# A change to a kernel

A Trainium2 kernel in raw Bass for eight cores. Each change is traced through the code before it is run; then its result is given, and at the end why.

## The inputs

From the reference program:

~~~python
kernel_name = 'mk_seq_postln_d1_jaxref_1024_83fb88'
def setup_inputs(seed: int = 0):
    np.random.seed(seed)
    _w = jnp.asarray
    def _L0_attn_setup():
        import jax, jax.numpy as jnp
        import numpy as np
        D_MODEL = 1024
        NUM_HEADS = 16
        HEAD_DIM = D_MODEL // NUM_HEADS
        key = jax.random.key(seed)
        ks = jax.random.split(key, 7)
        B, T, C = (4, 2048, D_MODEL)
        s = 1.0 / np.sqrt(C)
        return {'x': jax.random.normal(ks[0], (B, T, C), dtype=jnp.float32), 'ln_gamma': jnp.ones((C,), dtype=jnp.float32), 'ln_beta': jnp.zeros((C,), dtype=jnp.float32), 'w_qkv': jax.random.normal(ks[1], (C, 3 * C), dtype=jnp.float32) * s, 'b_qkv': jnp.zeros((3 * C,), dtype=jnp.float32), 'w_out': jax.random.normal(ks[2], (C, C), dtype=jnp.float32) * s, 'b_out': jnp.zeros((C,), dtype=jnp.float32)}
    _L0_attn_in = _L0_attn_setup()
    def _L0_ffn_setup():
        import jax, jax.numpy as jnp
        import numpy as np
        D_MODEL = 1024
        M = 64
        INNER = 16
        key = jax.random.key(seed)
        ks = jax.random.split(key, 9)
        def init(k, shape, fan_in):
            bound = 1.0 / np.sqrt(fan_in)
            return jax.random.uniform(k, shape, jnp.float32, -bound, bound)
        x = jax.random.normal(ks[0], (16, 4096, D_MODEL), dtype=jnp.float32)
        Win = init(ks[1], (D_MODEL, M), D_MODEL)
        bin_ = init(ks[2], (M,), D_MODEL)
        W1 = init(ks[3], (M, INNER), 1)
        b1 = init(ks[4], (M, INNER), 1)
        W2 = init(ks[5], (M, INNER), INNER)
        b2 = init(ks[6], (M,), INNER)
        Wout = init(ks[7], (M, D_MODEL), M)
        bout = init(ks[8], (D_MODEL,), M)
        return {'x': x, 'Win': Win, 'bin_': bin_, 'W1': W1, 'b1': b1, 'W2': W2, 'b2': b2, 'Wout': Wout, 'bout': bout}
    _L0_ffn_in = _L0_ffn_setup()
    _d = {
        "L0_attn_x": _L0_attn_in["x"],
        "L0_attn_ln_gamma": _L0_attn_in["ln_gamma"],
        "L0_attn_ln_beta": _L0_attn_in["ln_beta"],
        "L0_attn_w_qkv": _L0_attn_in["w_qkv"],
        "L0_attn_b_qkv": _L0_attn_in["b_qkv"],
        "L0_attn_w_out": _L0_attn_in["w_out"],
        "L0_attn_b_out": _L0_attn_in["b_out"],
        "L0_ffn_Win": _L0_ffn_in["Win"],
        "L0_ffn_bin_": _L0_ffn_in["bin_"],
        "L0_ffn_W1": _L0_ffn_in["W1"],
        "L0_ffn_b1": _L0_ffn_in["b1"],
        "L0_ffn_W2": _L0_ffn_in["W2"],
        "L0_ffn_b2": _L0_ffn_in["b2"],
        "L0_ffn_Wout": _L0_ffn_in["Wout"],
        "L0_ffn_bout": _L0_ffn_in["bout"],
    }
    _x0 = _d["L0_attn_x"]
    _d["L0_attn_x"] = jax.random.normal(jax.random.fold_in(jax.random.key(seed), 1), (4, 4096, 1024), dtype=_x0.dtype)
    del _x0
    return _d
~~~

## The kernel

This version passes the check below. Parts that the changes do not touch are left out, as marked.

~~~python
from contextlib import ExitStack
import numpy as np
import ml_dtypes
import concourse.bass as bass
import concourse.mybir as mybir
from concourse.alu_op_type import AluOpType
from concourse.bass_utils import run_bass_kernel_spmd
F32 = mybir.dt.float32
BF16 = mybir.dt.bfloat16
AF = mybir.ActivationFunctionType
AX = mybir.AxisListType
ALU = AluOpType
T_FULL = 4096
T_OWN = 2048
C = 1024
NPAIR = 8
NQT = 4
NKT = 32
NIT = NPAIR * NQT
RUN = NKT // 2
DSTEPS = 3 * RUN
PHASE2 = NPAIR * DSTEPS
TOTAL = NIT * RUN
def value_cuts(n):
    cuts, x0 = [], 0
    for i in range(n):
        w = 128 * (2 + (i + 1) * (32 - 2 * n) // n - i * (32 - 2 * n) // n)
        cuts.append((x0, w))
        x0 += w
    return cuts
CUTS = {}
for p in range(1, NPAIR):
    CUTS["Q", p] = [(320 * i, 320) for i in range(4)] + [(1280 + 256 * i, 256) for i in range(3)]
    CUTS["K", p] = [(320 * i, 320) for i in range(12)] + [(3840, 256)]
    CUTS["V", p] = value_cuts(12 if p == 1 else 13)
TAIL0 = PHASE2 - 16
RUNS = [(p, qt) for p in range(NPAIR) for qt in range(3)]
RUNS += [(p, 3) for p in reversed(range(NPAIR))]
EPS = 1e-5
MINUS_LN8 = -2.0794415416798357
def group0(n, r):
    if n >= 6:
        return 16 + (n - 6) + 2 * r
    return 3 * n + r if n < 4 else 12 + 2 * (n - 4) + r
def owner(j):
    if j % 4 == 1:
        return "a"
    return "g" if j % 2 == 0 and 4 <= j < 28 else "v"
def normalised(j):
    return sum(owner(i) == owner(j) for i in range(j + 1))
def last_of(j, who):
    return sum(owner(i) == who for i in range(j + 1))
def side_units():
    order = []
    for p in range(1, NPAIR):
        q, k, v = ([(kind, p, n) for n in range(len(CUTS[kind, p]))] for kind in "QKV")
        b = [("B", p, n) for n in range(4)]
        order += q + k[:2] + b[:1] + k[2:9] + b[1:2] + k[9:] + v[:2] + b[2:3] + v[2:3] + b[3:] + v[3:]
    return {4 * (i // 3) + 1 + i % 3: u for i, u in enumerate(order)}
def tail_units():
    rows = """O0 -- O0, O0 -- O0, O0 -- O0, O0 O0 --,
        O1 T0 T0, O1 -- O1, T0 T0 S0, H0 O1 H0, H0 O1 H0, H0 O1 H0, H0 H0 G0, F0 O1 F0,
        F0 O1 F0, F0 -- F0, F0 T1 F0, T1 T1 T1, S1 H1 H1, H1 O2 H1, H1 O2 H1, H1 O2 H1,
        G1 O2 F1, O2 F1 F1, O2 F1 F1, O2 F1 F1, O2 F1 --, T2 T2 --, -- -- T2, T2 S2 H2,
        H2 H2 H2, H2 H2 H2, H2 G2 F2, F2 F2 F2, F2 F2 F2, F2 P3 P3, P3 P3 P3, P3 P3 P3"""
    u, count = {}, {}
    for gap, row in enumerate(rows.split(",")):
        for k, name in enumerate(row.split()):
            if name == "--":
                continue
            n = count[name] = count.get(name, -1) + 1
            part = (n // 2, n % 2) if name[0] in "OFP" else (n, 0)
            u[TAIL0 + 4 * gap + 1 + k] = (name[0], int(name[1])) + part
    return u
def chore_steps():
    at = {}
    unit = {u: D for D, u in TAIL.items()}
    def ready(c):
        kind, s, tt = c
        last = tt - tt % 2 + 1
        if kind in "ab":
            return unit["O", s, tt, "ab".index(kind)]
        if kind in "cd":
            return unit["F", s, tt, "cd".index(kind)]
        if kind in "nx":
            return at.get(("b", s, last), TOTAL) + 4 if kind == "n" else at.get(("n", s, tt), TOTAL)
        if kind == "y":
            return at.get(("d", s, last), TOTAL) + 4
        return at.get(("y", s - 2, tt), TOTAL) + (7 if s == 2 else 12)
    def due(c):
        kind, s, tt = c
        if kind in "nx":
            return unit["T", s, tt, 0] - 1
        if kind == "r":
            return unit["OOOP"[s], s, tt, 0] - 1
        return ready(c) + (4 if kind in "abcd" else 6)
    todo = [(k, s, tt) for s in range(3) for tt in range(4) for k in "abnxcdy"]
    todo += [("r", s, tt) for s in (2, 3) for tt in range(4)]
    for D in range(TAIL0, TOTAL):
        if D % RUN == 0:
            continue
        now = [c for c in todo if ready(c) <= D]
        if now:
            c = min(now, key=due)
            at[c] = D
            todo.remove(c)
    return at
def unit_at(D):
    if D % 4 == 0:
        return ("Z", D // 4 - 1) if D else None
    if D >= TAIL0:
        return TAIL.get(D)
    return UNITS.get(D)
def count_misc():
    m = {}
    for n in range(2, 4):
        m["B", 0, n] = len(m)
    for D in range(TOTAL + 1):
        u = unit_at(D)
        if u and D >= TAIL0 and D % 4:
            m[u] = len(m)
        elif u:
            m[("Z", 0, u[1]) if u[0] == "Z" else u] = len(m)
    return m
def narrow_columns(u):
    return u is not None and (u[0] == "Z" or u[0] == "B" and u[2] < 3)
def heavy(D):
    return D >= TAIL0 and D % 4 != 0 and D in TAIL and TAIL[D][0] in "OSGP"
def weigh_steps():
    at, late = {}, []
    for D in range(1, TOTAL + 1):
        late += [2 * D - 2, 2 * D - 1]
        if heavy(D) and len(late) == 2 and D % 4 != 3 and not heavy(D + 1):
            continue
        at[D], late = late, []
    return at
UNITS = side_units()
TAIL = tail_units()
CHORE = chore_steps()
WEIGHED = weigh_steps()
CHORE_AT = {D: c for c, D in CHORE.items()}
MISC = count_misc()
MAXIMA = {D: u[1] for D, u in UNITS.items() if u[0] == "B" and u[2] == 3}
def build_nc():
    nc = bass.Bass("TRN2", target_bir_lowering=False)
    def IN(name, shape, dt=F32):
        return nc.dram_tensor(name, shape, dt, kind="ExternalInput").ap()
    x_hbm = IN("x", [T_FULL, C])
    wqkv = IN("wqkv", [24, 128, C])
    wout = IN("wout", [C, C])
    bout = IN("bout", [C])
    win = IN("win", [C, 64])
    rw1 = IN("rw1", [64, C])
    w2b = IN("w2b", [C, 64])
    wfo = IN("wfo", [64, C])
    bffo = IN("bffo", [C])
    ident_h = IN("ident", [128, 128], BF16)
    onesb_h = IN("onesb", [128, 128], BF16)
    identf_h = IN("identf", [128, 128])
    pack_h = IN("pack", [128, 52])
    sel_h = IN("sel", [128, 128])
    kv_hbm = nc.dram_tensor("kv", [6, 2, 128, T_FULL], BF16).ap()
    zd_hbm = nc.dram_tensor("zd", [NPAIR * NQT, 4, 512], F32).ap()
    rd_hbm = nc.dram_tensor("rd", [NPAIR * NQT, 2, 512], F32).ap()
    out_hbm = nc.dram_tensor("out", [T_OWN, C], F32, kind="ExternalOutput").ap()
    es = ExitStack()
    with es:
        def SB(name, shape, dt):
            return es.enter_context(nc.sbuf_tensor(name, shape, dt))
        def SEM(name):
            return es.enter_context(nc.semaphore(name))
        ident_sb = SB("ident_sb", [128, 128], BF16)
        onesb_sb = SB("onesb_sb", [128, 128], BF16)
        identf_sb = SB("identf_sb", [128, 128], F32)
        pack_sb = SB("pack_sb", [128, 52], F32)
        bqkvT_sb, gamT_sb, betT_sb, b1T_sb = (
            pack_sb[:, 0:24], pack_sb[:, 24:32], pack_sb[:, 32:40], pack_sb[:, 40:48])
        bin_sb, b2_sb = pack_sb[0:64, 48:49], pack_sb[0:64, 49:50]
        negB_sb = SB("negB_sb", [128, NPAIR], F32)
        attnT_sb = SB("attnT_sb", [128, NPAIR * T_OWN], BF16)
        eps_ap, mln8_ap = pack_sb[:, 50:51], pack_sb[:, 51:52]
        d_const, d_pack = SEM("d_const"), SEM("d_pack")
        d_x = [SEM(f"d_x{i}") for i in range(8)]
        d_w = [SEM("d_w0"), SEM("d_w1")]
        d_wt = SEM("d_wt")
        d_o = [SEM(f"d_o{i}") for i in range(8)]
        with ExitStack() as e1:
            def S1(name, shape, dt):
                return e1.enter_context(nc.sbuf_tensor(name, shape, dt))
            def P1(name, shape, dt):
                return e1.enter_context(nc.psum_tensor(name, shape, dt))
            def SEM1(name):
                return e1.enter_context(nc.semaphore(name))
            kT_sb = S1("kT_sb", [128, 2 * T_FULL], BF16)
            v_sb = S1("v_sb", [128, 2 * T_FULL], BF16)
            qT_sb = S1("qT_sb", [128, 2 * 1536], BF16)
            q3_sb = S1("q3_sb", [128, NPAIR * 512], BF16)
            xhq_sb = S1("xhq_sb", [128, 8 * T_FULL], BF16)
            PT_sb = S1("PT_sb", [128, 16 * 1024], BF16)
            xtile_sb = PT_sb[:].bitcast(F32)
            xh_sb = attnT_sb[:, 0:8 * C]
            sq0_sb = attnT_sb[:, 8 * C:14 * C]
            sq_sb = S1("sq_sb", [128, 2 * C], BF16)
            wq_sb = S1("wq_sb", [128, 2 * 3072], BF16)
            wout_sb = xhq_sb[:, 0:8 * C]
            u_sb = xhq_sb[:, 8 * C:24 * C].bitcast(F32)
            boutbc_sb = xhq_sb[:, 24 * C:26 * C].bitcast(F32)
            bffo_sb = xhq_sb[0:1, 26 * C:28 * C].bitcast(F32)
            x2T_sb = xhq_sb[:, 28 * C:32 * C]
            hT_sb = x2T_sb
            win_sb, w2b_sb = wq_sb[:, 2048:2560], wq_sb[:, 2560:3072]
            rw1_sb, sT_sb = wq_sb[0:64, 3072:4096], wq_sb[0:64, 5120:5632]
            wfo_sb, gT_sb = wq_sb[:, 4096:5120], wq_sb[:, 5632:6144]
            parts_sb = x2T_sb[0:1, 0:3 * C]
            stats2_sb = S1("stats2_sb", [128, 96], F32)
# ... lines 216 to 271 left out
            def utile(s, tt):
                o = (4 * (s % 2) + tt) * C
                return u_sb[:, o:o + C]
            def x2bf(tt):
                if tt < 2:
                    return wq_sb[:, tt * C:(tt + 1) * C]
                return sq_sb[:, (tt - 2) * C:(tt - 1) * C]
            def bank(b, rows=128):
                return banks_ps[0:rows, b * 512:b * 512 + 512]
            def q_of(p, n):
                if n == 3:
                    return q3_sb[:, p * 512:p * 512 + 512]
                o = (p % 2) * 1536 + n * 512
                return qT_sb[:, o:o + 512]
            def q_part(p, x0, w):
                if x0 >= 1536:
                    return q_of(p, 3)[:, x0 - 1536:x0 - 1536 + w]
                return qT_sb[:, (p % 2) * 1536 + x0:(p % 2) * 1536 + x0 + w]
            def kv_buf(p):
                return (p % 2) * T_FULL
            def wq(p, r, kc, lo, hi):
                o = (p % 2) * 3072 + r * 1024 + kc * 128
                return wq_sb[:, o + lo:o + hi]
            def xhT(kc, lo, hi):
                return xhq_sb[:, kc * T_FULL + lo:kc * T_FULL + hi]
            def xt_block(u, k):
                o = (u % 3) * 2048 + k * 512
                return tp_ps[:, o:o + 512]
            with nc.Block() as block:
# ... lines 301 to 330 left out
                        if tt < 3:
                            y.wait_ge(a_out, tt + 1)
                        else:
                            y.wait_ge(v_out, 13)
                        y.dma_start(out=out_hbm[1536 + 128 * tt:1664 + 128 * tt, :],
                                    in_=utile(3, tt)).then_inc(d_last[tt], 16)
                    for b in range(8):
                        y.wait_ge(d_o[b], 32 if b < 4 else 16)
                    for tt in range(4):
                        y.wait_ge(d_last[tt], 16)
                @block.gpsimd
                def _(g):
                    def weights(p):
                        for r, m in enumerate((8 + p, 16 + p, p)):
                            o = (p % 2) * 3072 + r * 1024
                            g.dma_start(out=wq_sb[:, o:o + 1024],
                                        in_=wqkv[m]).then_inc(d_w[p % 2], 16)
                    def spill(p):
                        kb = kv_buf(p)
                        for r, src in enumerate((kT_sb, v_sb)):
                            g.dma_start(out=kv_hbm[p, r], in_=src[:, kb:kb + T_FULL]
                                        ).then_inc(d_sp[p % 2], 16)
                    def normalise(j):
                        s8 = j % 8
                        g.wait_ge(a_rstd, j // 2 + 1)
                        if j >= 8:
                            g.wait_ge(t_xt, 2 * (j // 4) - 2)
                        g.tensor_scalar(
                            xh_sb[:, s8 * C:(s8 + 1) * C], xtile_sb[:, s8 * C:(s8 + 1) * C],
                            mv_sb[:, 2 * s8:2 * s8 + 1], rstd_sb[:, s8:s8 + 1],
                            op0=ALU.subtract, op1=ALU.mult).then_inc(g_xh)
                    weights(0)
                    for j in range(32):
                        if owner(j) == "g":
                            normalise(j)
                    g.wait_ge(v_xh, normalised(27))
                    weights(1)
                    g.wait_ge(a_g0, 19)
                    g.wait_ge(v_v0, 1)
                    spill(0)
                    for p in range(2, NPAIR):
                        if p == 2:
                            g.wait_ge(t_g0, 20)
                        else:
                            g.wait_ge(t_m, MISC["V", p - 2, len(CUTS["V", p - 2]) - 1] + 1)
                        weights(p)
                        if p - 1 < 6:
                            g.wait_ge(v_m, MISC["V", p - 1, len(CUTS["V", p - 1]) - 1] + 1)
                            spill(p - 1)
                    def residual(s, tt):
                        b = 4 * (s % 2) + tt
                        if s >= 2:
                            g.wait_ge(d_o[b], 16)
                        row0 = s * 512 + tt * 128
                        g.dma_start(out=utile(s, tt), in_=x_hbm[row0:row0 + 128, :]
                                    ).then_inc(d_r[b], 16)
                    def restore(p):
                        kb = kv_buf(p)
                        g.wait_ge(d_sp[p % 2], 32 * (p // 2 + 1))
                        g.wait_ge(t_pv, 24 + 6 - p)
                        g.dma_start(out=kT_sb[:, kb:kb + T_FULL], in_=kv_hbm[p, 0]
                                    ).then_inc(d_kv[p % 2], 16)
                        g.dma_start(out=v_sb[:, kb:kb + T_FULL], in_=kv_hbm[p, 1]
                                    ).then_inc(d_vv[p % 2], 16)
                    def store(s, tt):
                        row0 = s * 512 + tt * 128
                        g.wait_ge(v_out, 4 * s + tt + 1)
                        g.dma_start(out=out_hbm[row0:row0 + 128, :], in_=utile(s, tt)
                                    ).then_inc(d_o[4 * (s % 2) + tt], 16)
                    g.wait_ge(t_m, MISC["V", 7, len(CUTS["V", 7]) - 1] + 1)
                    g.dma_start(out=bffo_sb, in_=bffo[None, :]).then_inc(d_bf, 16)
                    g.wait_ge(d_z[3], 32 * 21)
                    g.dma_start(out=wout_sb.rearrange("p (kc m) -> p kc m", kc=8),
                                in_=wout.rearrange("(kc p) m -> p kc m", p=128)
                                ).then_inc(d_wt, 16)
                    g.dma_start(out=boutbc_sb, in_=bout.partition_broadcast(128)
                                ).then_inc(d_bo, 16)
                    for tt in range(4):
                        residual(0, tt)
                    for dst, src in (
                            (win_sb.rearrange("p (kc m) -> p kc m", kc=8),
                             win.rearrange("(kc p) m -> p kc m", p=128)),
                            (rw1_sb, rw1),
                            (w2b_sb.rearrange("p (kc m) -> p kc m", kc=8),
                             w2b.rearrange("(kc p) m -> p kc m", p=128)),
                            (wfo_sb[0:64, :], wfo)):
                        g.dma_start(out=dst, in_=src).then_inc(d_wt, 16)
                    g.wait_ge(v_bf, 5)
                    for k in range(3):
                        g.dma_start(out=wfo_sb[64 + k:65 + k, :],
                                    in_=parts_sb[:, k * C:(k + 1) * C]).then_inc(d_wt, 16)
                    g.wait_ge(d_z[3], 32 * 22)
                    for tt in range(4):
                        residual(1, tt)
                    restore(5)
                    restore(4)
                    for tt in range(2):
                        store(0, tt)
                        residual(2, tt)
                    restore(3)
                    for tt in range(2, 4):
                        store(0, tt)
                        residual(2, tt)
                    restore(2)
                    store(1, 0)
                    restore(1)
                    residual(3, 0)
                    store(1, 1)
                    residual(3, 1)
                    for tt in range(2, 4):
                        store(1, tt)
                        residual(3, tt)
                    restore(0)
                    for tt in range(4):
                        store(2, tt)
                @block.vector
                def _(v):
                    def stats(j):
                        xt = xtile_sb[:, (j % 8) * C:(j % 8 + 1) * C]
                        o = (j % 2) * 12
                        v.wait_ge(d_x[j % 8], 16 * (j // 8 + 1))
                        if j >= 2:
                            v.wait_ge(v_stats, j - 1)
                        v.bn_stats(stats_sb[:, o:o + 6], xt[:, 0:512])
                        v.bn_stats(stats_sb[:, o + 6:o + 12], xt[:, 512:1024]).then_inc(v_bn)
                    def aggregate(j):
                        if j >= 8:
                            v.wait_ge(a_rstd, (j - 8) // 2 + 1)
                            v.wait_ge(a_xh, last_of(j - 8, "a"))
                            if j >= 12:
                                v.wait_ge(g_xh, last_of(j - 8, "g"))
                        v.wait_ge(v_bn, j + 1)
                        v.bn_aggr(mv_sb[:, 2 * (j % 8):2 * (j % 8) + 2],
                                  stats_sb[:, (j % 2) * 12:(j % 2) * 12 + 12]).then_inc(v_stats)
                        if j % 4 == 1:
                            v.wait_ge(v_stats, j + 1)
                            v.tensor_scalar(nmean_sb[:, j // 4 % 2:j // 4 % 2 + 1],
                                            mv_sb[:, 2 * (j % 8):2 * (j % 8) + 1], -1.0, None,
                                            op0=ALU.mult, op1=ALU.bypass).then_inc(v_nm)
                    def normalise(j):
                        s8 = j % 8
                        v.wait_ge(a_rstd, j // 2 + 1)
                        if j >= 8:
                            v.wait_ge(t_xt, 2 * (j // 4) - 2)
                        v.tensor_scalar(
                            xh_sb[:, s8 * C:(s8 + 1) * C], xtile_sb[:, s8 * C:(s8 + 1) * C],
                            mv_sb[:, 2 * s8:2 * s8 + 1], rstd_sb[:, s8:s8 + 1],
                            op0=ALU.subtract, op1=ALU.mult).then_inc(v_xh)
                    def squares0(o, src, group):
                        w = src.shape[-1]
                        v.wait_ge(a_g0, group + 1)
                        v.tensor_tensor(sq0_sb[:, o:o + w], src, src, op=ALU.mult).then_inc(v_sq)
                    def scale_shift(n):
                        if n == 0:
                            v.wait_ge(d_pack, 16)
                        v.wait_ge(t_xt, 2 * n + 2)
                        for kc in range(4, 8):
                            ins = v.tensor_scalar(xhT(kc, n * 512, n * 512 + 512),
                                                  xt_block(2 * n + 1, kc - 4),
                                                  gamT_sb[:, kc:kc + 1], betT_sb[:, kc:kc + 1],
                                                  op0=ALU.mult, op1=ALU.add)
                        ins.then_inc(v_xt)
                    for j in range(35):
                        if j < 32:
                            stats(j)
                        if j >= 3 and owner(j - 3) == "v":
                            normalise(j - 3)
                        if j >= 8 and j % 4 == 0:
                            scale_shift((j - 8) // 4)
                        if j < 32:
                            aggregate(j)
                    squares0(0, qT_sb[:, 0:1536], group0(2, 2))
                    squares0(1536, q3_sb[:, 0:512], group0(3, 2))
                    squares0(2048, kT_sb[:, 0:2048], group0(3, 0))
                    scale_shift(7)
                    squares0(4096, kT_sb[:, 2048:3584], group0(6, 0))
                    squares0(5632, kT_sb[:, 3584:4096], group0(7, 0))
                    def squares(p, ci):
                        kb, qb = kv_buf(p), (p % 2) * 1536
                        if ci == 0:
                            v.wait_ge(v_m, MISC["Q", p, 6] + 1)
                            qs = qT_sb[:, qb:qb + 1536]
                            v.tensor_tensor(sq_sb[:, 0:1536], qs, qs, op=ALU.mult)
                            dst, src = sq_sb[:, 1536:2048], q_of(p, 3)
                        else:
                            v.wait_ge(v_m, MISC["K", p, 6 * ci] + 1)
                            v.wait_ge(t_m, MISC["B", p, ci - 1] + 1)
                            dst = sq_sb[:]
                            src = kT_sb[:, kb + 2048 * (ci - 1):kb + 2048 * ci]
                        v.tensor_tensor(dst, src, src, op=ALU.mult).then_inc(v_sq)
                    def bound(p, ci):
                        m = MISC["B", p, ci]
                        v.wait_ge(t_m, m + 1)
                        if ci < 3:
                            if p == 0:
                                v.tensor_reduce(nm_sb[:, 0:1], misc_ps[:, 0:16],
                                                axis=AX.X, op=ALU.max)
                                v.tensor_reduce(nm_sb[:, 1:2], misc_ps[:, 16:48],
                                                axis=AX.X, op=ALU.max).then_inc(v_m)
                                v.wait_ge(v_m, m + 1)
                            else:
                                v.tensor_reduce(nm_sb[:, ci:ci + 1], misc_ps,
                                                axis=AX.X, op=ALU.max).then_inc(v_m)
                                if ci < 2:
                                    return
                                v.wait_ge(v_m, m + 1)
                                v.tensor_tensor(nm_sb[:, 1:2], nm_sb[:, 1:2], nm_sb[:, 2:3],
                                                op=ALU.max).then_inc(v_bd)
                                v.wait_ge(v_bd, p)
                            v.wait_ge(d_const, 48)
                            for h in range(2):
                                ins = v.tensor_scalar(
                                    nmb_sb[:, 128 * h:128 * h + 128], onesb_sb[:],
                                    nm_sb[:, h:h + 1], None, op0=ALU.mult, op1=ALU.bypass)
                            ins.then_inc(v_nmb)
                        else:
                            v.tensor_reduce(
                                nm_sb[:, 4:6],
                                misc_ps[:, 0:256].rearrange("p (h c) -> p h c", h=2),
                                axis=AX.X, op=ALU.max).then_inc(v_m)
                    def negB(p):
                        v.wait_ge(a_bd, 3 * p + 3)
                        v.tensor_scalar(negB_sb[:, p:p + 1], nm_sb[:, 9:10], -1.0, -1.0,
                                        op0=ALU.mult, op1=ALU.add).then_inc(v_negB)
                    def read_unit(u):
                        kind, p, n = u
                        if kind == "B":
                            bound(p, n)
                            return
                        x0, w = CUTS[kind, p][n]
                        o, ps = kv_buf(p) + x0, misc_ps[:, 0:w]
                        v.wait_ge(t_m, MISC[kind, p, n] + 1)
                        if kind == "K" and n == 0 and p >= 2:
                            v.wait_ge(d_sp[p % 2], 32 * (p // 2))
                        if kind == "V":
                            v.tensor_copy(v_sb[:, o:o + w], ps).then_inc(v_m)
                        elif kind == "K":
                            v.tensor_scalar(kT_sb[:, o:o + w], ps, bqkvT_sb[:, 8 + p:9 + p],
                                            None, op0=ALU.add, op1=ALU.bypass).then_inc(v_m)
                            if n in (6, 12):
                                squares(p, n // 6)
                        else:
                            v.tensor_scalar(q_part(p, x0, w), ps, bqkvT_sb[:, p:p + 1],
                                            None, op0=ALU.add, op1=ALU.bypass).then_inc(v_m)
                            if n == 6:
                                squares(p, 0)
                    def read_sums(b):
                        it, k = b // 4, b % 4
                        za = zacc_sb[:, (it % 2) * 512:(it % 2) * 512 + 512]
                        v.wait_ge(t_m, MISC["Z", 0, b] + 1)
                        if k == 0:
                            if it >= 2:
                                v.wait_ge(d_z[0], 16 * (it - 1))
                            v.tensor_copy(za, misc_ps).then_inc(v_m)
                        else:
                            v.wait_ge(v_m, MISC["Z", 0, b - 1] + 1)
                            v.tensor_tensor(za, misc_ps, za, op=ALU.add).then_inc(v_m)
                        if k == 3:
                            v.wait_ge(v_m, MISC["Z", 0, b] + 1)
                            v.engine_nop().then_inc(v_z)
                    def pv_out(it):
                        v.wait_ge(t_pv, it + 1)
                        v.tensor_copy(pvs_sb[:, (it % 2) * 512:(it % 2) * 512 + 512],
                                      pv_ps).then_inc(v_pv)
                    def reciprocals(it):
                        zc = zc_sb[:].rearrange("p (h e j) -> p h e j", h=2, e=2)
                        v.wait_ge(d_z[1], 16 * (it + 1))
                        if it >= 1:
                            v.wait_ge(d_z[2], 16 * it)
                        zr = zr_sb[:].rearrange("p (h j) -> p h j", h=2)
                        v.tensor_tensor(zr, zc[:, :, 0, :], zc[:, :, 1, :],
                                        op=ALU.add).then_inc(v_za)
                        v.wait_ge(v_za, 2 * it + 1)
                        v.reciprocal(zr_sb[:], zr_sb[:]).then_inc(v_zr)
                    def finish(it):
                        p, qt = RUNS[it]
                        pvs = pvs_sb[:, (it % 2) * 512:(it % 2) * 512 + 512]
                        o = p * T_OWN + qt * 512
                        v.wait_ge(d_z[3], 32 * (it + 1))
                        v.wait_ge(v_pv, it + 1)
                        v.tensor_tensor(pvs, pvs, zb_sb[:], op=ALU.mult).then_inc(v_za)
                        v.wait_ge(v_za, 2 * it + 2)
                        v.tensor_scalar(attnT_sb[:, o:o + 512], pvs, bqkvT_sb[:, 16 + p:17 + p],
                                        None, op0=ALU.add, op1=ALU.bypass).then_inc(v_fin)
                    for ci in range(2, 4):
                        bound(0, ci)
                    negB(0)
                    v.wait_ge(t_g0, 20)
                    v.tensor_copy(v_sb[:, 7 * 512:8 * 512], late_ps[1]).then_inc(v_v0)
                    def split_bias(k):
                        part = parts_sb[:, (k // 2) * C:(k // 2 + 1) * C]
                        if k == 0:
                            v.wait_ge(t_m, MISC["V", 7, len(CUTS["V", 7]) - 1] + 1)
                            v.memset(wfo_sb[64:128, :], 0.0)
                            v.memset(gT_sb[64:128, :], 0.0)
                            v.wait_ge(d_bf, 16)
                        else:
                            v.wait_ge(v_bf, k)
                        if k % 2 == 0:
                            v.tensor_copy(part, bffo_sb).then_inc(v_bf)
                        else:
                            v.tensor_tensor(bffo_sb, bffo_sb, part,
                                            op=ALU.subtract).then_inc(v_bf)
                    def x_plus_bias(s, tt):
                        ut = utile(s, tt)
                        v.wait_ge(d_bo, 16)
                        v.wait_ge(d_r[4 * (s % 2) + tt], 16 * (1 + s // 2))
                        v.scalar_tensor_tensor(ut, ut, 2.0, boutbc_sb, op0=ALU.mult,
                                               op1=ALU.add).then_inc(v_xr)
                    def half_stats(s, tt, h, st, m0):
                        n = 4 * s + tt
                        o = (m0 // 4 + tt) * 12 + 6 * h
                        if n >= 4:
                            v.wait_ge(st, n - 3)
                        return v.bn_stats(stats2_sb[:, o:o + 6],
                                          utile(s, tt)[:, h * 512:h * 512 + 512])
                    def join_stats(s, tt, st, m0):
                        n = 4 * s + tt
                        o, m = (m0 // 4 + tt) * 12, m0 + 2 * (n % 8)
                        v.bn_aggr(mv2_sb[:, m:m + 2], stats2_sb[:, o:o + 12]).then_inc(st)
                    def tile_stats(s, tt, bn, st, m0):
                        n = 4 * s + tt
                        half_stats(s, tt, 0, st, m0)
                        half_stats(s, tt, 1, st, m0).then_inc(bn)
                        v.wait_ge(bn, n + 1)
                        join_stats(s, tt, st, m0)
                        v.wait_ge(st, n + 1)
                    def scaled(dst, s, tt, m0):
                        n = 4 * s + tt
                        m, r = m0 + 2 * (n % 8), m0 // 2 + n % 8
                        return v.tensor_scalar(
                            dst, utile(s, tt), mv2_sb[:, m:m + 1], rstd2_sb[:, r:r + 1],
                            op0=ALU.subtract, op1=ALU.mult)
                    def chore(c):
                        kind, s, tt = c
                        n = 4 * s + tt
                        if kind == "a":
                            v.wait_ge(v_m, MISC["O", s, tt, 0] + 1)
                            half_stats(s, tt, 0, v_st1, 0)
                        elif kind == "b":
                            v.wait_ge(v_m, MISC["O", s, tt, 1] + 1)
                            half_stats(s, tt, 1, v_st1, 0).then_inc(v_bn1)
                            v.wait_ge(v_bn1, n + 1)
                            join_stats(s, tt, v_st1, 0)
                        elif kind == "n":
                            v.wait_ge(a_rs1, n // 2 + 1)
                            if s >= 1:
                                v.wait_ge(t_m, MISC["T", s - 1, tt, 0] + 1)
                            scaled(x2bf(tt), s, tt, 0)
                        elif kind == "x":
                            scaled(utile(s, tt), s, tt, 0).then_inc(v_x2)
                        elif kind == "c":
                            v.wait_ge(v_m, MISC["F", s, tt, 0] + 1)
                            half_stats(s, tt, 0, v_st2, 16)
                        elif kind == "d":
                            v.wait_ge(v_m, MISC["F", s, tt, 1] + 1)
                            half_stats(s, tt, 1, v_st2, 16).then_inc(v_bn2)
                            v.wait_ge(v_bn2, n + 1)
                            join_stats(s, tt, v_st2, 16)
                        elif kind == "y":
                            v.wait_ge(a_rs2, n // 2 + 1)
                            scaled(utile(s, tt), s, tt, 16).then_inc(v_out)
                        else:
                            x_plus_bias(s, tt)
                    def read_tail(u):
                        kind, s, tt, nh = u
                        v.wait_ge(t_m, MISC[u] + 1)
                        uh = utile(s, tt)[:, nh * 512:nh * 512 + 512] if kind in "OFP" else None
                        if kind in "OP":
                            v.wait_ge(v_xr, 4 * s + tt + 1)
                            v.tensor_tensor(uh, misc_ps, uh, op=ALU.add).then_inc(v_m)
                        elif kind == "T":
                            v.tensor_copy(x2T_sb.rearrange("p (kc t) -> p kc t", kc=8)[
                                              :, :, tt * 128:tt * 128 + 128],
                                          misc_ps.bitcast(BF16).rearrange(
                                              "p (kc t) -> p kc t", kc=8)).then_inc(v_m)
                        elif kind == "S":
                            v.tensor_scalar(sT_sb, misc_ps[0:64, :], bin_sb, None,
                                            op0=ALU.add, op1=ALU.bypass).then_inc(v_m)
                        elif kind == "H":
                            v.tensor_scalar(hT_sb[:, tt * 512:tt * 512 + 512], misc_ps,
                                            b1T_sb[:, tt:tt + 1], 0.0,
                                            op0=ALU.add, op1=ALU.max).then_inc(v_m)
                        elif kind == "G":
                            v.tensor_scalar(gT_sb[0:64, :], misc_ps[0:64, :], b2_sb, None,
                                            op0=ALU.add, op1=ALU.bypass).then_inc(v_m)
                        else:
                            v.wait_ge(v_x2, 4 * s + tt + 1)
                            v.tensor_tensor(uh, misc_ps, uh, op=ALU.add).then_inc(v_m)
                    for D in range(TOTAL):
                        u = unit_at(D)
                        if u and u[0] == "Z":
                            read_sums(u[1])
                            if D % RUN == 0:
                                pv_out(D // RUN - 1)
                        elif u and D < TAIL0:
                            read_unit(u)
                        elif u:
                            read_tail(u)
                        if D in CHORE_AT:
                            chore(CHORE_AT[D])
                        if TAIL0 - 14 <= D < TAIL0 - 9:
                            split_bias(D - (TAIL0 - 14))
                        if D == TAIL0 - 9:
                            v.memset(gT_sb[64:67, :], 1.0)
                        if TAIL0 - 4 <= D < TAIL0:
                            x_plus_bias(0, D - (TAIL0 - 4))
                        if PHASE2 - 6 <= D < PHASE2 - 2:
                            x_plus_bias(1, D - (PHASE2 - 6))
                        late = D // RUN == 22
                        if D >= RUN and D % RUN == (10 if late else 8):
                            reciprocals(D // RUN - 1)
                        if D >= RUN and D % RUN == (15 if late else 14):
                            finish(D // RUN - 1)
                        if D - 4 in MAXIMA:
                            negB(MAXIMA[D - 4])
                    read_sums(TOTAL // 4 - 1)
                    pv_out(NIT - 1)
                    for h in range(2):
                        pvs = pvs_sb[:, 512 + 256 * h:768 + 256 * h]
                        v.wait_ge(a_rz, h + 1)
                        v.wait_ge(v_pv, NIT)
                        v.tensor_tensor(pvs, pvs, zb_sb[:, 256 * h:256 * h + 256],
                                        op=ALU.mult).then_inc(v_za)
                        v.wait_ge(v_za, 2 * NIT - 1 + h)
# ... lines 756 to 758 left out
                    def scaled_mean(tt, m0, nmr):
                        m, r = m0 + 2 * (4 + tt), m0 // 2 + 4 + tt
                        v.tensor_scalar(nmr_sb[:, m0 // 4 + tt:m0 // 4 + tt + 1],
                                        mv2_sb[:, m:m + 1], rstd2_sb[:, r:r + 1], -1.0,
                                        op0=ALU.mult, op1=ALU.mult).then_inc(nmr)
# ... lines 764 to 797 left out
                def _(s):
# ... lines 799 to 815 left out
                    def evac0(n, r):
                        g = group0(n, r)
                        s.wait_ge(t_g0, g + 1)
                        if r == 1:
                            s.copy(out=v_sb[:, n * 512:n * 512 + 512],
                                   in_=late_ps[0] if g == 18 else bank0[g % 2]).then_inc(a_g0)
                        else:
                            s.activation(out=q_of(0, n) if r else kT_sb[:, n * 512:n * 512 + 512],
                                         in_=bank0[g % 2], func=AF.Identity,
                                         bias=bqkvT_sb[:, 8 - 4 * r:9 - 4 * r]).then_inc(a_g0)
                    def scale_shift(n):
                        s.wait_ge(t_xt, 2 * n + 1)
                        for kc in range(4):
                            ins = s.activation(out=xhT(kc, n * 512, n * 512 + 512),
                                               in_=xt_block(2 * n, kc), func=AF.Identity,
                                               scale=gamT_sb[:, kc:kc + 1],
                                               bias=betT_sb[:, kc:kc + 1])
                        ins.then_inc(a_xt)
# ... lines 834 to 847 left out
                    def slab(n):
                        if n < 8:
                            rstd(4 * n)
                            normalise(4 * n + 1)
                        if n >= 1:
                            scale_shift(n - 1)
                        if n < 8:
                            rstd(4 * n + 2)
# ... lines 856 to 866 left out
                    def bound(p):
                        s.wait_ge(v_m, MISC["B", p, 3] + 1)
                        if p >= 1:
                            s.wait_ge(v_negB, p)
                        s.activation(out=nm_sb[:, 6:8], in_=nm_sb[:, 4:6],
                                     func=AF.Ln, bias=0.0).then_inc(a_bd)
                        s.wait_ge(a_bd, 3 * p + 1)
                        s.activation(out=nm_sb[:, 8:9], in_=nm_sb[:, 7:8], func=AF.Identity,
                                     scale=0.5, bias=mln8_ap).then_inc(a_bd)
                        s.wait_ge(a_bd, 3 * p + 2)
                        s.activation(out=nm_sb[:, 9:10], in_=nm_sb[:, 6:7], func=AF.Exp,
                                     scale=0.5, bias=nm_sb[:, 8:9]).then_inc(a_bd)
                    bound(0)
                    def rstd_tail(n, w, m0, st, ln, rs, count):
                        m = m0 + 2 * (n % 8)
                        r = rstd2_sb[:, m0 // 2 + n % 8:m0 // 2 + n % 8 + w]
                        var = mv2_sb[:, m:m + 2 * w].rearrange(
                            "p (t two) -> p two t", two=2)[:, 1, :]
                        s.wait_ge(st, n + w)
                        if n >= 8:
                            s.wait_ge(v_out if m0 else v_x2, n + w - 8)
                        s.activation(out=r, in_=var, func=AF.Ln, bias=eps_ap).then_inc(ln)
                        s.wait_ge(ln, count)
                        s.activation(out=r, in_=r, func=AF.Exp, scale=-0.5).then_inc(rs)
                    for i in range(NIT * NKT):
# ... lines 892 to 894 left out
                        if i >= 16 and i % 8 == 0:
                            s.wait_ge(t_m, MISC["Z", 0, i // 8 - 2] + 1)
                        s.wait_ge(t_s, i + 1)
                        s.activation(
# ... lines 899 to 902 left out
                        D = i // 2
# ... lines 904 to 911 left out
                    def small_half(h):
                        s.wait_ge(t_sT, h + 1)
                        s.activation(out=sT_sb[:, 256 * h:256 * h + 256],
                                     in_=bank(1 + 2 * h, 64)[:, 0:256], func=AF.Identity,
                                     bias=bin_sb).then_inc(a_sT)
                    def transposed(tt):
                        s.wait_ge(t_x2T, tt + 1)
                        s.copy(out=x2T_sb.rearrange("p (kc t) -> p kc t", kc=8)[
                                   :, :, tt * 128:tt * 128 + 128],
                               in_=bank(2 * tt).bitcast(BF16).rearrange(
                                   "p (kc t) -> p kc t", kc=8)).then_inc(a_x2T)
# ... lines 923 to 958 left out
                def _(t):
                    t.wait_ge(d_const, 48)
                    def k_or_q(ps, p, r, x0):
                        for kc in range(8):
                            for h in range(2):
                                ins = t.matmul(ps[64 * h:64 * h + 64, :],
                                               wq(p, r, kc, 64 * h, 64 * h + 64),
                                               xhT(kc, x0, x0 + ps.shape[-1]),
                                               start=kc == 0, stop=kc == 7,
                                               skip_group_check=True)
                        return ins
                    def values(ps, p, x0):
                        for blk in range(ps.shape[-1] // 128):
                            o = x0 + blk * 128
                            for kc in range(8):
                                for h in range(2):
                                    ins = t.matmul(
                                        ps[64 * h:64 * h + 64, blk * 128:blk * 128 + 128],
                                        xhT(kc, o + 64 * h, o + 64 * h + 64),
                                        wq(p, 1, kc, 0, 128), start=kc == 0, stop=kc == 7,
                                        skip_group_check=True)
                        return ins
# ... lines 981 to 1022 left out
                    def bound(p, ci):
                        m = MISC["B", p, ci]
                        if m >= 1:
                            t.wait_ge(v_m, m)
# ... lines 1027 to 1046 left out
                    def unit(u):
                        kind, p, n = u
                        if kind == "B":
                            bound(p, n)
                            return
                        x0, w = CUTS[kind, p][n]
                        t.wait_ge(v_m, MISC[kind, p, n])
                        if kind == "Q" and n == 0:
                            t.wait_ge(d_w[p % 2], 48 * (p // 2 + 1))
# ... lines 1056 to 1060 left out
                    def sums(b):
                        m = MISC["Z", 0, b]
                        t.wait_ge(v_m, m)
                        for j in range(4):
                            for g in range(4):
                                i = 8 * b + 2 * j + g % 2
                                o = (i % 16) * 1024 + (g // 2) * 512
                                ins = t.matmul(misc_ps[32 * g:32 * g + 32, :], onesb_sb[:, 0:32],
                                               PT_sb[:, o:o + 512], start=j == 0, stop=j == 3,
                                               skip_group_check=True)
                        ins.then_inc(t_m)
                    def scores(i):
# ... lines 1073 to 1079 left out
                        if kt == 0 and qt == 0 and p >= 1:
                            t.wait_ge(v_m, MISC["K", p, 12] + 1)
                        if kt == 0 and qt == 3 and p < 6:
                            t.wait_ge(d_kv[p % 2], 16 * ((7 - p) // 2))
# ... lines 1084 to 1087 left out
                    def weigh(i, narrow):
# ... lines 1089 to 1092 left out
                        if qt == 0 and p >= 1:
                            for n, (x0, w) in enumerate(CUTS["V", p]):
                                if x0 == kt * 128:
                                    t.wait_ge(v_m, MISC["V", p, n] + 1)
                        if a and qt == 3 and p < 6:
                            t.wait_ge(d_vv[p % 2], 16 * ((7 - p) // 2))
# ... lines 1099 to 1112 left out
                    def project_out(ps, s, tt, nh, kcs):
                        row0 = s * 512 + tt * 128
                        for kc in kcs:
                            for h in range(0, 128, 64):
                                o = kc * T_OWN + row0 + h
                                ins = t.matmul(
                                    ps[h:h + 64, :], attnT_sb[:, o:o + 64],
                                    wout_sb[:, kc * 1024 + nh * 512:kc * 1024 + nh * 512 + 512],
                                    start=kc == kcs[0], stop=kc == kcs[-1],
                                    skip_group_check=True)
                        return ins
                    def transposed(ps, tt):
                        for kc in range(8):
                            ins = t.transpose(ps.bitcast(BF16)[:, kc * 128:kc * 128 + 128],
                                              x2bf(tt)[:, kc * 128:kc * 128 + 128], ident_sb[:])
                        return ins
                    def transposed_halves(ps, tt):
                        for kc in range(8):
                            for h in range(0, 128, 64):
                                o = kc * 128 + h
                                ins = t.transpose(
                                    ps.bitcast(BF16)[h:h + 64, kc * 128:kc * 128 + 128],
                                    x2bf(tt)[:, o:o + 64], ident_sb[:])
                        return ins
                    def part_out(b, kc):
                        row0 = 1536 + b // 2 * 128
                        return t.matmul(
                            bank(b), attnT_sb[:, kc * T_OWN + row0:kc * T_OWN + row0 + 128],
                            wout_sb[:, kc * 1024 + b % 2 * 512:kc * 1024 + b % 2 * 512 + 512],
                            start=kc == 1, stop=kc == 0, skip_group_check=True)
                    def small_in(ps, x0):
                        for kc in range(8):
                            o = kc * 512 + x0
                            ins = t.matmul(ps, win_sb[:, kc * 64:kc * 64 + 64],
                                           x2T_sb[:, o:o + ps.shape[-1]],
                                           start=kc == 0, stop=kc == 7, skip_group_check=True)
                        return ins
                    def small_out(ps, js):
                        for j in js:
                            ins = t.matmul(ps, w2b_sb[:, j * 64:j * 64 + 64],
                                           hT_sb[:, j * 512:j * 512 + 512],
                                           start=j == 0, stop=j == 7, skip_group_check=True)
                        return ins
                    def hidden(ps, j):
                        return t.matmul(ps, rw1_sb[:, j * 128:j * 128 + 128], sT_sb,
                                        start=True, stop=True, skip_group_check=True)
                    def ffn_out(ps, tt, nh):
                        return t.matmul(ps, gT_sb[:, tt * 128:tt * 128 + 128],
                                        wfo_sb[:, nh * 512:nh * 512 + 512],
                                        start=True, stop=True, skip_group_check=True)
                    def ffn_out_halves(ps, tt, nh):
                        for h in range(0, 128, 64):
                            o = tt * 128 + h
                            ins = t.matmul(ps[h:h + 64, :], gT_sb[:, o:o + 64],
                                           wfo_sb[:, nh * 512:nh * 512 + 512],
                                           start=True, stop=True, skip_group_check=True)
                        return ins
                    def tail_unit(u):
                        kind, s, tt, nh = u
                        t.wait_ge(v_m, MISC[u])
                        if kind == "O":
                            if s + tt + nh == 0:
# ... lines 1175 to 1202 left out
                    for D in range(TOTAL + 1):
# ... lines 1204 to 1218 left out
                        elif u:
                            tail_unit(u)
                        for i in WEIGHED.get(D, ()):
                            weigh(i, narrow_columns(u))
                    t.wait_ge(a_exp, NIT * NKT)
# ... lines 1224 to 1264 left out
_NC_CACHE = {}
def kernel(**inputs):
# ... lines 1267 to 1283 left out
    M, INNER = 64, 16
# ... lines 1285 to 1329 left out
~~~

## The check

Each version is built for the chip and then run in the instruction-level simulator with its race detector on. The run must end, and the outputs must be finite and agree with the reference within bounds. A version can fail by a data race, a semaphore race, a deadlock, NaN or inf, wrong values, a read of memory that it has not written, or a refusal by the build. The simulator fills memory that was never written with NaN and refuses most reads of bytes that still belong to an earlier tile. The race detector takes semaphore waits and drains, with what follows from them, as order. Queue order serves between TensorE's matmuls and transposes, except in the row-tile case below; on another engine it does not order a compute instruction's write after an earlier compute instruction's read, whatever the distance. It also counts as data races, when nothing orders them, two engines on one PSUM bank and 32-partition quadrant, reads included; two matmuls from different row tiles of one tiling mode into one bank and quadrant; and two Pool instructions in which different Q7 cores both read or both write the same 16 partitions, the cores being counted from each operand's start partition. A wait on an engine's compute instruction covers its earlier compute instructions. Most reads of SBUF or PSUM bytes last written under another tensor's name are refused, padding included.

## Change 1, to the kernel above

~~~diff
--- before.py
+++ after.py
@@ -30,7 +30,10 @@
     return cuts
 CUTS = {}
 for p in range(1, NPAIR):
-    CUTS["Q", p] = [(320 * i, 320) for i in range(4)] + [(1280 + 256 * i, 256) for i in range(3)]
+    if p == 1:
+        CUTS["Q", p] = [(320 * i, 320) for i in range(4)] + [(1280 + 256 * i, 256) for i in range(3)]
+    else:
+        CUTS["Q", p] = [(256 * i, 256) for i in range(8)]
     CUTS["K", p] = [(320 * i, 320) for i in range(12)] + [(3840, 256)]
     CUTS["V", p] = value_cuts(12 if p == 1 else 13)
 TAIL0 = PHASE2 - 16
@@ -508,7 +511,7 @@
                     def squares(p, ci):
                         kb, qb = kv_buf(p), (p % 2) * 1536
                         if ci == 0:
-                            v.wait_ge(v_m, MISC["Q", p, 6] + 1)
+                            v.wait_ge(v_m, MISC["Q", p, len(CUTS["Q", p]) - 1] + 1)
                             qs = qT_sb[:, qb:qb + 1536]
                             v.tensor_tensor(sq_sb[:, 0:1536], qs, qs, op=ALU.mult)
                             dst, src = sq_sb[:, 1536:2048], q_of(p, 3)
@@ -572,7 +575,7 @@
                         else:
                             v.tensor_scalar(q_part(p, x0, w), ps, bqkvT_sb[:, p:p + 1],
                                             None, op0=ALU.add, op1=ALU.bypass).then_inc(v_m)
-                            if n == 6:
+                            if n == len(CUTS["Q", p]) - 1:
                                 squares(p, 0)
                     def read_sums(b):
                         it, k = b // 4, b % 4
~~~

### Trace

1. Hunks in order.
 - Hunk 1: `CUTS["Q", p]` keeps 7 pieces for p=1 and becomes 8 pieces of 256 for p=2..7. This changes `side_units`, `UNITS`, `MISC`, `MAXIMA` and the columns of `misc_ps` that Q units fill.
 - Hunk 2: `squares(p, 0)` waits on v_m for the last Q piece.
 - Hunk 3: `squares(p, 0)` is called after the last Q piece.

2. Do the new pieces cover q correctly? They start at 0, 256, ..., 1792. Pieces 0..5 end at 1536 and go to `qT_sb`. Pieces 6 and 7 satisfy `if x0 >= 1536` and land at q3 offsets 0 and 256. No piece straddles 1536, and `misc_ps[:, 0:256]` lies within one bank. Hunks 2 and 3 both use index 7 for p>=2 and 6 for p=1, so the squares follow all the writes. This closes.

3. Do the units still fit before the tail? Pair 1 has 7+13+12+4 = 36 units. Pairs 2..7 had 37 each and now have 38. The total goes from 258 to 264. The last index is 263, so D = 4*87+1+2 = 351, below TAIL0 = 368. `split_bias(0)` runs at D=354 and waits for the last V of pair 7 (D=351), which is earlier. No overwrite of units occurs.

4. Are K and V of each pair still in time? In pair 7 the start is 226. K12 has offset 22, so index 248 and D=331, before 336. V0 (offset 23) is at D=333. V3 (index 254) is at D=339, and its first block is kt=7, weighed at D=340. V12 is at D=351 and starts at kt=29; i=672+29=701 is weighed at D=351 after the side unit of that step. K and V close for pair 7, the latest pair.

5. Is the bound in time? In `order`, B3 had offset 26 (7 q, 13 k, b0, b1, v0, v1, b2, v2 before it). It is now 27 for p>=2.
 - p=2: index 63, D=85; `negB` at D=89; the pair starts at 96.
 - p=4: index 139, D=186; negB at 190; start 192.
 - p=5: index 177, D=237; negB at 241; start 240.
 - p=6: index 215, D=287; negB at 291; start 288.
 - p=7: index 253, D=338; negB at 342; start 336.
 Before the change, p=7 had index 247, D=330, negB at 334, still ahead of 336. p=6 had index 210, D=281, negB at 285, ahead of 288.

6. What does a late negB do? The vector queue issues it by `if D - 4 in MAXIMA: negB(MAXIMA[D - 4])`, after the reads of that D. It writes `negB_sb[:, p:p+1]`, the per-pair bound. Most of the exp, with any wait of it on `v_negB`, is in left-out lines, as is where ScalarE calls `bound(p)` for p >= 1. The column for p has no other printed writer, and the exp of pair p's first score cannot correctly use it before `v_negB` reaches p+1.

7. Walk p=6. `weigh_steps` puts i=2D-2 and 2D-1 at step D, so i=576, the first of pair 6, is weighed on TensorE at D=289, after that step's unit. It consumes PT from exp(576), so it needs that exp. Exp(576) needs negB(6). VectorE reaches negB(6) only at D=291, after `read_unit` for D=290 and D=291, each with `v.wait_ge(t_m, MISC[...] + 1)`. The units of D=290 and 291 stand on TensorE behind `weigh(576, ...)` of D=289. The cycle is exp(576) -> negB(6) -> t_m of D=290 -> weigh(576) -> exp(576).

8. Is pair 7 even tighter? Its B3 matmul itself is at D=338, while weigh(672) is at D=337 and needs negB(7). No arrangement of ScalarE's bound helps, since its `s.wait_ge(v_m, MISC["B", p, 3] + 1)` needs the unit at 338. The cycle closes again.

9. Could pair 5 stop earlier? Its negB is at D=241, after the read of unit 241, which TensorE issues before weigh(480). The vector side can get there. Whether `bound(5)` stands before exp(480) on ScalarE is in left-out lines. Either outcome leaves pair 6.

10. Could the exp lack a wait on v_negB? Then a write of `negB_sb` and its read on ScalarE would be unordered, which the race detector would already report in the passing version. The wait is therefore expected, so the late producer leads to a standstill.

11. Forecast: columns, counts and K/V deadlines hold, but the added Q unit per pair accumulates until pair 6's bound comes after the work that needs it. The engines are expected to wait on each other in a circle at D=289 or somewhat earlier, on every schedule. The remaining doubt is the unprinted exp wait.

Verdict before the run: it deadlocks (chance of passing: 3 in 100).

### Result

The version deadlocked.

~~~text
DeadlockException: Deadlock detected!
simulate(): machine quiescent with 5 timeline(s) still parked — deadlock:
  Core 0: PE waits for ACT, ACT waits for DVE, DVE waits for PE.
  Core 0: PE is stuck at I-14517 (EventSemaphore, just before kernel.py:1087): a_exp (Sem144) is 480 and must be >= 481. ACT I-4402 (Activation, kernel.py:901) would add 1, but comes 3 instructions after I-4399, where ACT is stuck; 543 more instructions would add to it.
  Core 0: ACT is stuck at I-4399 (EventSemaphore, just before kernel.py:901): v_negB (Sem142) is 5 and must be >= 6. DVE I-1775 (TensorScalarPtr, kernel.py:556) would add 1, but comes 10 instructions after I-1765, where DVE is stuck; 2 more instructions would add to it.
  Core 0: DVE is stuck at I-1765 (EventSemaphore, just before kernel.py:590): t_m (Sem136) is 241 and must be >= 242. PE I-14538 (Matmult, kernel.py:1071) would add 1, but comes 21 instructions after I-14517, where PE is stuck; 250 more instructions would add to it.
  Core 0: SP is stuck at I-230 (EventSemaphore, just before kernel.py:319): v_z (Sem147) is 14 and must be >= 15. DVE I-1769 (ISA, kernel.py:593) would add 1, but comes 4 instructions after I-1765, where DVE is stuck; 17 more instructions would add to it.
  Core 0: PL is stuck at I-483 (EventSemaphore, just before kernel.py:354): v_m (Sem137) is 241 and must be >= 252. DVE I-1767 (TensorTensor, kernel.py:590) would add 1, but comes 2 instructions after I-1765, where DVE is stuck; 250 more instructions would add to it.
~~~

## Trying a fix

Step 5 found the slip; the stop is one pair before step 7's. `MISC` is D+1 here, so DVE's t_m 242 is the read at D=240. `negB(5)`, which makes v_negB 6, stands at D=241, since the eighth Q piece makes 38 units a pair and moves B3 to D=237. ACT needs it for exp 480. PE needs a_exp 481, likely for a score ahead of unit 240, so DVE cannot pass D=240. Pairs 6 and 7 are later still. A repair must restore 37 units. Moving B3 alone cannot repair pair 7: K12 stands at D=331, after the old B3 at D=330. Twelve V pieces absorb the extra unit, and one V piece moves behind B2.

~~~diff
--- before.py
+++ after.py
@@ -36,5 +36,5 @@
         CUTS["Q", p] = [(256 * i, 256) for i in range(8)]
     CUTS["K", p] = [(320 * i, 320) for i in range(12)] + [(3840, 256)]
-    CUTS["V", p] = value_cuts(12 if p == 1 else 13)
+    CUTS["V", p] = value_cuts(12)
 TAIL0 = PHASE2 - 16
 RUNS = [(p, qt) for p in range(NPAIR) for qt in range(3)]
@@ -59,5 +59,7 @@
         q, k, v = ([(kind, p, n) for n in range(len(CUTS[kind, p]))] for kind in "QKV")
         b = [("B", p, n) for n in range(4)]
-        order += q + k[:2] + b[:1] + k[2:9] + b[1:2] + k[9:] + v[:2] + b[2:3] + v[2:3] + b[3:] + v[3:]
+        cut = 9 - len(q)
+        order += q + k[:2] + b[:1] + k[2:9] + b[1:2] + k[9:]
+        order += v[:cut] + b[2:3] + v[cut:cut + 1] + b[3:] + v[cut + 1:]
     return {4 * (i // 3) + 1 + i % 3: u for i, u in enumerate(order)}
 def tail_units():
~~~

Each later pair has 8+13+12+4 = 37 units, 258 in all. B2 and B3 return to offsets 24 and 26, so `negB(5)`, `negB(6)` and `negB(7)` stand at D=236, 285 and 334, before their pairs. Pair 1 is unchanged. Pair 7's K12 is at D=325; its last V is at D=343. V widths reach 384 columns, as in pair 1. The risk is a left-out line tied to the old Q or V numbering. Chance of passing: 92 in 100.

The patched version passed the check.

The pass bears out the cause and the twelve V pieces with the reordering together; the reordering was not run alone, and no chip ran it. It cures the fault and keeps the eight Q pieces, giving up the thirteen-piece V split. False: "`negB(5)` [...] at D=236"; unit 173 puts it at D=235. "A repair must restore 37 units" is unproven. That PE's wait is a score's rests on the message's line 1087, which falls inside `scores`; the line itself is left out. Fewer K pieces are another place.

## Why change 1 failed

Each engine passes its waits in program order, so a producer queued behind a wait that needs its own result never runs; the code and the message show this. Before the change `negB(5)` stood five steps ahead of its pair and `negB(7)` two. A chip would hang too, because these are real semaphore waits; the debugging page names an unsatisfiable set of waits as a cause of hangs (not run).

The trace in hindsight. Step 5 decided it: its units, its D values and `negB at 241; start 240` all recount correctly.

Step 9 is false at "The vector side can get there". The trace looked only at `weigh(480)` in D=241 and so passed pair 5. It never considered TensorE's wait for `a_exp` ahead of `sums(59)`, the unit of D=240.

The cycles of steps 7 and 8 follow from the code, given the exp's wait on `v_negB`, but were not reached. The patched version has neither, with `negB(6)` at D=285 and `negB(7)` at D=334. Step 11 names pair 6's bound as the first that comes too late, which is false: pair 5's already does. Its "at D=289 or somewhat earlier" covers the stop only through its hedge.

Step 10 inferred the exp's wait, and the message confirms it. Steps 6 and 9 leaned on left-out ScalarE lines.

To carry over. When a change adds a unit to a fixed schedule that repeats per pair, recompute for every later pair the step at which its bound is issued against the pair's first step. Test each pair also against waits of work issued ahead, not only against the consuming matmul; such a wait can fail before the consuming matmul's step.
